# A change to a kernel

A Trainium2 kernel in raw Bass. Each change is traced through the code before it is run; then its result is given, and at the end why.

## The inputs

From the reference program:

~~~python
kernel_name = 'mk_gnn_resnorm_d2_gnn_r8_48f0ff'
~~~

The reference program's inputs, by name, type and shape:

~~~text
x: float32 [6250, 128]
src: int32 [206250]
dst: int32 [206250]
edge_attr_64: float32 [206250, 64]
L0_gnn_W_pre: float32 [320, 128]
L0_gnn_b_pre: float32 [128]
L0_gnn_W_post1: float32 [1664, 128]
L0_gnn_b_post1: float32 [128]
L0_gnn_W_post2: float32 [128, 128]
L0_gnn_b_post2: float32 [128]
L1_gnn_gcn_w: float32 [128, 128]
L1_gnn_gcn_b: float32 [128]
L1_gnn_gat_w: float32 [128, 256]
L1_gnn_att_src: float32 [2, 128]
L1_gnn_att_dst: float32 [2, 128]
L1_gnn_gat_b: float32 [128]
L1_gnn_ln_gamma: float32 [128]
L1_gnn_ln_beta: float32 [128]
~~~

## The kernel

This version passes the check below. Parts that the changes do not touch are left out, as marked.

~~~python
from contextlib import ExitStack
import concourse.bass as bass
from concourse import mybir
F32 = mybir.dt.float32
BF16 = mybir.dt.bfloat16
F16 = mybir.dt.float16
I32 = mybir.dt.int32
ALU = mybir.AluOpType
ACT = mybir.ActivationFunctionType
ds = bass.ds
N = 6250
E = 206250
NP = 6400
NB = NP // 128
CH = 512
NPR = (E + 2 * CH - 1) // (2 * CH)
NCH = 2 * NPR
EP = NCH * CH
COLS = EP // 128
W = 32
WB0 = 64
TMAX = 816
TJ = (TMAX + 127) // 128
TP = TJ * 128
TK = 2 * TMAX + 24
TLESS = 64
BIG = 1.0e30
# ... lines 28 to 32 left out
NW = ND * DW
# ... lines 34 to 41 left out
class Entry:
    def __init__(self, i, o):
        self.i, self.o = i, o
    def at(self, n=0):
        return self.i + (self.o + n)
    def slot(self, m):
        return self.o % m
    def uses(self, m, n=0):
        return (self.i + (self.o + m * (1 + n))) // m
    def first(self, m):
        return isinstance(self.i, int) and self.i + self.o < m
def pipeline(eng, T, U, D, stages):
    for i in range(D):
        for lag, f in stages:
            if i >= lag:
                f(Entry(i // U * U, i % U - lag))
    with eng.bass.Fori(D, T, U, engines=bass.OrderedEngineSet([eng.engine])) as i:
        for k in range(U):
            for lag, f in stages:
                f(Entry(i, k - lag))
    for k in range(D):
        for lag, f in stages:
            if k < lag:
                f(Entry(T, k - lag))
class Chain:
    def __init__(self, eng, sem):
        self.eng, self.sem, self.n = eng, sem, 0
# ... lines 69 to 76 left out
def build(nc, d, out, upto=99):
    with ExitStack() as top:
        def sem(name):
            return top.enter_context(nc.semaphore(name))
        def sbt(stack, name, shape, dt=F32):
            return stack.enter_context(nc.sbuf_tensor(name, shape, dt))
        def pst(stack, name, shape, dt=F32):
            return stack.enter_context(nc.psum_tensor(name, shape, dt))
# ... lines 85 to 94 left out
        XS = dram("XS", [NP, 128])
        RPD = dram("RPD", [NP])
        VL = dram("VL", [EP + 384, 2])
        WTD = dram("WTD", [2, NR * 128])
        TAB = dram("TAB", [NP, 130])
        ADT = dram("ADT", [NP, 2])
        DQ = dram("DQ", [3, NP])
        DEG = dram("DEG", [NP])
        acc = sbt(top, "acc", [128, 5, NP])
        baseF = sbt(top, "baseF", [128, TMAX + 16])
        tb = sbt(top, "tb", [128, 4 * CH], I32)
        ident = sbt(top, "ident", [128, 128])
        iotaW = sbt(top, "iotaW", [128, WB0])
        nid = sbt(top, "nid", [128, 1])
        ones = sbt(top, "ones", [128, 128])
# ... lines 110 to 112 left out
        s_sync = sem("s_sync")
        s_pad = sem("s_pad")
        l_gw = sem("l_gw")
        with ExitStack() as ph:
# ... lines 117 to 132 left out
            rowi = hl[0:1, :, 0:NCH + 1]
# ... lines 134 to 180 left out
            def _(e):
                e.memset(ident[:, :], 0.0).then_inc(p_c, 1)
                e.wait_ge(p_c, 1)
                e.affine_select(out=ident[:, :], in_=ident[:, :], compare_op=ALU.not_equal, fill=1.0,
                                base=0, pattern=[[-1, 128]], channel_multiplier=1).then_inc(p_c, 1)
                e.memset(ones[:, :], 1.0).then_inc(p_c, 1)
# ... lines 187 to 195 left out
                e.iota(odd[:, :], pattern=[[0, 1]], base=0, channel_multiplier=1).then_inc(p_c, 1)
                e.memset(bpre[:, :], 0.0).then_inc(p_c, 1)
                e.memset(vp[:, :], -1.0).then_inc(p_c, 1)
                e.memset(acc[:, 1:3, :], 0.0).then_inc(p_z, 1)
# ... lines 200 to 207 left out
                e.dma_start(tb[0:1, 0:2 * TMAX].rearrange("a (k n) -> a k n", k=2), TBI.rearrange("(a k n) -> a k n", a=1, k=2)[:, :, 0:TMAX]).then_inc(p_fin, 16)
                e.dma_start(baseF[:, 0:TMAX], TBF[0:TMAX].partition_broadcast(128)).then_inc(p_fin, 16)
                e.wait_ge(p_fin, 112)
            @blk.tensor
            def _(e):
                e.wait_ge(p_in, 48)
                e.wait_ge(p_c, 3)
                for b in range(NB):
# ... lines 216 to 222 left out
                    e.matmul(t[:, 128:256], ones[:, :], bpre[:, :], start=False, stop=True).then_inc(p_mm, 1)
# ... lines 224 to 230 left out
            def _(e):
# ... lines 232 to 235 left out
                def chunks(g):
                    n = min(128, NCH - g * 128)
                    e.dma_start(mc[0:n, g % 3, :, :], d["meta"][g * 128:g * 128 + n, :, :]).then_inc(p_mc[g], 16)
# ... lines 239 to 244 left out
                for k in range(8):
                    e.mul(acc[:, 3 + k // 4, k % 4 * 1600:(k % 4 + 1) * 1600], ones[:, 0:1].to_broadcast([128, 1600]), 0.0).then_inc(p_z, 1)
                for b in range(NB):
# ... lines 248 to 251 left out
                    e.copy(stg[:, g % 2, b % 5, :], pw[b % 4][:, 0:256]).then_inc(p_ev, 1)
                for g in range(4):
                    n = min(128, NCH - g * 128)
                    e.wait_ge(p_v, g + 1)
                    e.dma_start(VL[g * 128 * CH:(g * 128 + n) * CH, :].rearrange("(c x) k -> c x k", c=n),
# ... lines 257 to 267 left out
            def _(e):
                ch = Chain(e, p_d)
                R = lambda k: rows[0:1, k, 0:NCH]
                e.wait_ge(p_row, 32)
                ch(e.tensor_copy(R(1), rowi[0:1, 0, 0:NCH]))
                ch(e.tensor_copy(R(2), rowi[0:1, 1, 0:NCH]))
                ch(e.memset(R(6), 1.0))
                ch.sync()
                ch(e.tensor_tensor(rowi[0:1, 0, 0:NCH], R(2), R(1), ALU.subtract))
                ch.sync()
                ch(e.tensor_scalar(rowi[0:1, 1, 0:NCH], rowi[0:1, 0, 0:NCH], 5, None, ALU.arith_shift_right))
                ch.sync()
                Q = lambda k: rows[0:1, k, 0:NPR]
                ch(e.tensor_tensor(Q(3), rowi[0:1, 1, 0:NCH:2], rowi[0:1, 1, 1:NCH:2], ALU.max))
                ch.sync()
                ch(e.tensor_scalar(Q(4), Q(3), 2.0, 2.0, ALU.mult, ALU.add))
                ch.sync()
                ch(e.tensor_tensor_scan(Q(5), Q(6), Q(4), 0.0, ALU.mult, ALU.add))
                ch.sync()
                ch(e.tensor_tensor(Q(0), Q(5), Q(4), ALU.subtract))
                ch.sync()
                for k, m in ((0, 2), (1, 3)):
                    o = rowi[0:1, 0, k:k + 1]
                    ch(e.tensor_scalar(o, rows[0:1, 5, NPR - 1:NPR], float(2 ** m - 1), None, ALU.add))
                    ch.sync()
# ... lines 293 to 298 stand in the diff
                e.wait_ge(p_c, 9)
                ch(e.tensor_scalar(cols[:, 4:5], cols[:, 5:6], float(WB0), float(-WB0), ALU.is_ge, ALU.mult))
                ch.sync()
                ch(e.tensor_tensor(nid[:, :], cols[:, 5:6], cols[:, 4:5], ALU.add))
                ch(e.tensor_copy(ob[:, 0, 0:NPR], pb[0][:, 0:NPR]))
                ch(e.tensor_copy(pf[:, :], pb[1][:, 0:NCH]))
                ch(e.tensor_scalar(odd[:, :], odd[:, :], 1, None, ALU.bitwise_and))
                ch.sync()
                ch(e.tensor_copy(cols[:, 6:7], odd[:, :]))
                ch(e.tensor_tensor(tmp[:, 0, 0:NPR], pf[:, 1:NCH:2], pf[:, 0:NCH:2], ALU.subtract))
                ch.sync()
                ch(e.tensor_scalar(tmp[:, 0, 0:NPR], tmp[:, 0, 0:NPR], float(-W // 2), None, ALU.add))
                ch.sync()
                ch(e.scalar_tensor_tensor(ob[:, 1, 0:NPR], tmp[:, 0, 0:NPR], cols[:, 6:7], pf[:, 0:NCH:2],
                                          ALU.mult, ALU.add))
                ch.sync()
                for j in range(TJ):
                    t = tcol[:, j:j + 1]
                    ch(e.tensor_scalar(tmp[:, 0, 0:NPR], ob[:, 0, 0:NPR], t, None, ALU.is_le))
                    ch.sync()
                    ch(e.tensor_reduce(cols[:, 0:1], tmp[:, 0, 0:NPR], mybir.AxisListType.X, ALU.add))
# ... lines 320 to 324 left out
                    for k in range(2):
                        ch(e.tensor_tensor(tmp[:, 1, 0:NPR], tmp[:, 0, 0:NPR], ob[:, k, 0:NPR], ALU.mult))
                        ch.sync()
                        ch(e.tensor_reduce(cols[:, 1 + k:2 + k], tmp[:, 1, 0:NPR], mybir.AxisListType.X, ALU.add))
                        ch.sync()
                    ch(e.tensor_tensor(cols[:, 3:4], t, cols[:, 1:2], ALU.subtract))
                    ch.sync()
                    ch(e.tensor_scalar(cols[:, 4:5], cols[:, 3:4], float(W // 2), cols[:, 2:3], ALU.mult, ALU.add))
                    ch(e.tensor_scalar(tabf[:, 0, j:j + 1], tabf[:, 0, j:j + 1], 2.0, cols[:, 6:7], ALU.mult, ALU.add))
                    ch.sync()
                    ch(e.tensor_scalar(tabf[:, 1, j:j + 1], cols[:, 4:5], float(N), None, ALU.min))
# ... lines 336 to 343 left out
                ch(e.tensor_scalar(mk2[:, :], mk2[:, :], BIG, None, ALU.mult))
                ch(e.tensor_copy(dp[:, :].bitcast(F32), dn[:, :]))
                ch.raises(p_msk)
                for g in range(4):
                    n = min(128, NCH - g * 128)
# ... lines 349 to 355 left out
                    part = lambda a: a.rearrange("c (s p) -> c s p", s=4)
# ... lines 357 to 392 left out
def wait(e, s, v):
    if not isinstance(v, int) or v > 0:
        e.wait_ge(s, v)
def keep(e, regs, j, b):
    e.reg_mov(regs[j.slot(len(regs))], b)
    return b
def kept(e, regs, j):
    return e.snap(regs[j.slot(len(regs))], min_val=0, max_val=N)
def wait_sync(e, s, v, pad):
    e.wait_ge(s, v)
    e.sem_inc(pad, 1)
def load_T(e, tb, k):
    return e.value_load(tb[0:1, TK + k:TK + k + 1], min_val=NCH - TLESS, max_val=TMAX - TLESS) + TLESS
def chunk_of(e, tb, j):
    return e.value_load(tb[0:1, ds(j.at(), 1)], min_val=0, max_val=NCH - 1)
def pair_of(e, tb, j):
    return e.value_load(tb[0:1, ds(j.at(), 1)], min_val=0, max_val=NCH - 2)
def wait_pair(e, s, j, n):
    if j.o % 2 == 0:
        e.wait_ge(s[j.slot(4) // 2], n * j.uses(4))
def base_of(e, tb, j):
    return e.value_load(tb[0:1, ds(j.at() + TMAX, 1)], min_val=0, max_val=N)
def phase_l0(nc, d, v):
    sbt, pst = v["sbt"], v["pst"]
    used = []
    def sem(name):
        used.append(nc.alloc_semaphore(name=name))
        return used[-1]
    acc, baseF, tb = v["acc"], v["baseF"], v["tb"]
    ident, iotaW, nid, onesb = v["ident"], v["iotaW"], v["nid"], v["onesb"]
    Atab, Btab, MM, MD, DF = v["Atab"], v["Btab"], v["MM"], v["MD"], v["DF"]
    with ExitStack() as ph:
# ... lines 425 to 430 left out
        G = sbt(ph, "G", [128, 4, 4, 128])
# ... lines 432 to 452 left out
        l_g = [v["sem"](f"l_g{k}") for k in range(4)]
# ... lines 454 to 458 left out
        s_a1 = sem("l_a1")
# ... lines 460 to 462 left out
        s_t1 = sem("l_t1")
# ... lines 464 to 471 left out
        s_i = sem("l_i")
        s_pool = v["s_pool"]
        s_pad = v["s_pad"]
        s_sync = v["s_sync"]
        blk = ph.enter_context(nc.Block())
        U, D = 4, 8
        @blk.sync
        def _(e):
            for k in range(4):
                e.dma_start(WB[0:64, k, :], d["wpre"][256:320, :]).then_inc(l_we, 16)
            T = load_T(e, tb, 0)
            regs = [e.alloc_register(f"l_chunk{k}") for k in range(4)]
            def loads(j):
# ... lines 485 to 488 left out
                bases = base_of(e, tb, j), base_of(e, tb, o)
# ... lines 490 to 492 left out
                if not j.first(4):
                    wait_sync(e, l_g[k], 64 * j.uses(4, -1), s_sync)
                    wait_sync(e, l_g[k + 1], 64 * j.uses(4, -1), s_sync)
                e.dma_start(ms[:, two, :], d["meta"][ds(c, 2), :, 0:4].rearrange("a p s -> p a s")).then_inc(l_ms[r], 16)
                if not j.first(4):
                    wait_sync(e, s_p1, done, s_sync)
                e.dma_start(ZR[0:64, two, :].rearrange("p a n -> p (a n)"), d["eft"][:, ds(e0, 2 * CH)]).then_inc(l_in[r], 16)
                for h in range(2):
                    e.dma_start(WB[64:KW, k + h, :], Btab[ds(bases[h], W), :]).then_inc(l_in[r], 16)
                if not j.first(4):
                    wait_sync(e, s_zr, done, s_sync)
                e.dma_start(dstb[64:KW, two, :].rearrange("p a n -> p (a n)"),
                            DF[ds(e0, 2 * CH)].partition_broadcast(W)).then_inc(l_db[r], 16)
            def load_dst(j):
# ... lines 507 to 510 left out
                if not j.first(4):
                    wait_sync(e, s_oh, j.at(-2), s_sync)
                e.dma_start(md[:, k:k + 2, :], MD[ds(c, 2), :, 4:12].rearrange("a p s -> p a s")).then_inc(l_md[k // 2], 16)
            pipeline(e, T, U, D, [(0, loads), (2, load_dst)])
        @blk.gpsimd
        def _(e):
            T = load_T(e, tb, 0)
            def gather(j):
# ... lines 519 to 523 left out
                for s in range(4):
                    e.indirect_dma_start(G[:, k, s, :], None, Atab,
                                         bass.IndirectOffsetOnAxis(ap=ms[:, k, s:s + 1], axis=0)).then_inc(l_g[k], 16)
            pipeline(e, T, U, D, [(0, gather)])
        @blk.vector
        def _(e):
            e.memset(ST[:, :, :, :], 0.0).then_inc(s_i, 1)
            e.memset(SN[:, :, :, :], 0.0).then_inc(s_i, 1)
            halves = ident[:, :].rearrange("p (a h n) -> p a h n", a=2, h=2)
            e.tensor_tensor(I2[:, :, :], halves[:, :, 0, :], halves[:, :, 1, :], ALU.add).then_inc(s_i, 1)
            e.wait_ge(s_i, 3)
            T = load_T(e, tb, 0)
            def d1(j):
                k = j.slot(4)
                wait_pair(e, l_db, j, 16)
                e.tensor_scalar(ZR[64:KW, k, :], dstb[64:KW, k, :], baseF[64:KW, ds(j.at(), 1)], nid[64:KW, 0:1],
                                ALU.subtract, ALU.is_equal).then_inc(s_zr, 1)
            def d2(j):
                wait(e, s_p1, j.at(1))
                wait(e, l_g[j.slot(4)], 64 * j.uses(4))
                e.tensor_tensor(EE[:, j.slot(4), 1, :], Z[:, :],
                                G[:, j.slot(4), :, :].rearrange("p s f -> p (s f)"), ALU.add).then_inc(s_d2, 1)
# ... lines 546 to 564 left out
            regs = [e.alloc_register(f"l_base{k}") for k in range(4)]
            def base(j):
                keep(e, regs, j, base_of(e, tb, j))
            def d4(j, S, n, lo, turn, s_out):
                b = kept(e, regs, j)
                wait(e, s_t1, turn)
# ... lines 571 to 580 left out
        def _(e):
            T = load_T(e, tb, 0)
            def a1(j):
                q = j.slot(4)
                wait(e, s_d2, j.at(1))
                e.activation(EE[:, q, 0, :], EE[:, q, 1, :], ACT.Relu).then_inc(s_r, 1)
                wait(e, s_r, j.at(1))
                e.activation(EE[:, q, 1, :], EE[:, q, 0, :], ACT.Square).then_inc(s_sq, 1)
            def half(j):
                k = j.slot(4)
                wait(e, s_oh, j.at(1))
                e.copy(ohb[:, k, :, :], oh[:, k, 0:4, :]).then_inc(s_a1, 1)
            def masks(j):
# ... lines 594 to 600 left out
                e.dma_start(mm2[:, r, :, :], MM[:, ds(c * CH, 2 * CH)].partition_broadcast(128)).then_inc(l_m[r], 16)
            def back(j, a):
                q = j.slot(2)
                wait(e, s_p3[a], j.at(1))
                e.copy(BS[:, q, a, :], BK[a][:, :]).then_inc(s_a2[a], 1)
# ... lines 606 to 609 left out
            def e1(j):
                wait(e, s_p2, j.at(1))
                if j.first(1):
                    e.wait_ge(s_i, 3)
                if not j.first(2):
                    wait(e, s_t1, j.at(-1))
                q = j.slot(2)
                p = slice(2 * q * W, (2 * q + 2) * W)
                e.copy(SN[p, q, :, :], SS[p, 0:256].rearrange("p (a n) -> p a n", a=2)).then_inc(s_e1, 1)
            def e2(j):
                wait(e, s_p4, j.at(1))
                wait(e, s_t1, j.at(1))
                q = j.slot(2)
                p = slice(2 * (1 - q) * W, 2 * (2 - q) * W)
                e.copy(SN[p, q, :, :], SX[p, 0:256].rearrange("p (a n) -> p a n", a=2)).then_inc(s_e2, 1)
            pipeline(e, T, U, D, [(5, e1), (2, a1), (2, masks), (3, half), (5, a2a), (5, a2b), (6, e2)])
        @blk.tensor
        def _(e):
            e.wait_ge(l_we, 64)
            e.wait_ge(s_i, 3)
            T = load_T(e, tb, 0)
# ... lines 631 to 664 left out
            def t1(j):
                turn(j)
                wait(e, s_a1, j.at(1))
                for s in range(4):
                    mm = e.matmul(TT[:, W * j.slot(2):W * j.slot(2) + W], onesb[:, :], ohb[:, j.slot(4), s, :], start=(s == 0), stop=(s == 3))
                mm.then_inc(s_t1, 1)
            def t2(j):
                if j.o >= -2:
                    wait(e, s_e2, j.at(1))
                    wait(e, s_d4a, T)
                    wait(e, s_d4b, j.at())
                    halves(j).then_inc(s_t1, 1)
# ... lines 677 to 697 left out
def steps(n, stages, before=None):
# ... lines 699 to 712 left out
def phase_n1(nc, d, v):
    sbt, pst = v["sbt"], v["pst"]
    used = []
    def sem(name):
        used.append(nc.alloc_semaphore(name=name))
        return used[-1]
    acc, ident, ones, dinv = v["acc"], v["ident"], v["ones"], v["dinv"]
    iotaW, nid, RPD = v["iotaW"], v["nid"], v["RPD"]
    X1D, XS, DQ, DEG = v["X1D"], v["XS"], v["DQ"], v["DEG"]
    NG = len(GROUPS)
    with ExitStack() as ph:
# ... lines 724 to 786 left out
        def _(e):
            e.dma_start(DEG.rearrange("(a n) -> a n", a=1), acc[0:1, 0, :]).then_inc(s_dg, 16)
# ... lines 789 to 819 left out
        def _(e):
# ... lines 821 to 868 left out
            def a2(g):
                c, n, _ = cols(g)
                q = g % 2
                e.wait_ge(s_sq, g + 1)
                ch(e.scalar_tensor_tensor(std[:, q, 0:n], acc[:, 0, c], 1.0, std[:, q, 0:n], ALU.min, ALU.mult))
                ch.raises(s_a2)
# ... lines 875 to 925 left out
        def _(e):
# ... lines 927 to 937 left out
            def h(g):
# ... lines 939 to 945 left out
                e.activation(xb[:, q, 0:n], xt[:, g % 3, 0:n], ACT.Identity, bias=b2[:, 0:1], scale=2.0).then_inc(s_h, 1)
# ... lines 947 to 950 left out
            def k(g):
                c, n, _ = cols(g)
                e.wait_ge(s_s, g + 1)
                e.copy(acc[:, 1, c], XT[:, 0:n]).then_inc(s_k, 1)
            steps(NG, [(2, h), (4, rs), (6, k), (0, roots)])
        @blk.tensor
        def _(e):
            e.wait_ge(s_dv, 1)
            e.transpose(DG[:, 0:NB], nm[:, 3, :], ident[0:NB, 0:NB]).then_inc(s_tq, 1)
# ... lines 960 to 1007 left out
def phase_sum(nc, d, v):
    sbt, pst = v["sbt"], v["pst"]
    used = []
    def sem(name):
        used.append(nc.alloc_semaphore(name=name))
        return used[-1]
    acc, ident, iotaW = v["acc"], v["ident"], v["iotaW"]
    XS, RPD, VL, WTD, tb, baseF = v["XS"], v["RPD"], v["VL"], v["WTD"], v["tb"], v["baseF"]
    s_sync, s_pool = v["s_sync"], v["s_pool"]
    with ExitStack() as ph:
# ... lines 1018 to 1032 left out
        meta = sbt(ph, "metac", [128, 4, 12], I32)
        G = sbt(ph, "Gc", [128, 4, 4, 128])
# ... lines 1035 to 1037 left out
        S = [pst(ph, f"Sc{k}", [128, 512]) for k in range(2)]
# ... lines 1039 to 1041 left out
        before = rest[:, NB * DB:NB * DB + 4 * NR * RUN]
# ... lines 1043 to 1045 left out
        l_mt = [sem(f"c_mt{k}") for k in range(4)]
        l_g = [v["sem"](f"c_g{k}") for k in range(4)]
        l_r = v["sem"]("c_r")
# ... lines 1049 to 1089 left out
        def _(e):
# ... lines 1091 to 1100 left out
            def load(x):
                k = x.slot(4)
                c = e.value_load(tb[0:1, ds(nth(e, j0, x), 1)], min_val=0, max_val=NCH - 1)
                if not x.first(4):
                    wait_sync(e, l_g[k], 64 * x.uses(4, -1), s_sync)
                    wait_sync(e, s_oh, x.at(-3), s_sync)
                e.dma_start(meta[:, k, :], d["meta"][ds(c, 1), :, :].rearrange("a p s -> (a p) s")).then_inc(l_mt[k], 16)
# ... lines 1108 to 1117 left out
        def _(e):
# ... lines 1119 to 1124 left out
            def gather(x):
                k = x.slot(4)
                wait(e, l_mt[k], 16 * x.uses(4))
# ... lines 1128 to 1130 left out
                for s in range(4):
                    e.indirect_dma_start(G[:, k, s, :], None, XS,
                                         bass.IndirectOffsetOnAxis(ap=meta[:, k, s:s + 1], axis=0)).then_inc(l_g[k], 16)
            e.wait_ge(s_jt, 1)
            X = entries(e)
# ... lines 1136 to 1138 left out
            for g in range(NR):
                e.indirect_dma_start(R[:, g, :], None, VL,
                                     bass.IndirectOffsetOnAxis(ap=wi[:, g:g + 1], axis=0)).then_inc(l_r, 16)
# ... lines 1142 to 1147 left out
        def _(e):
            ch = Chain(e, s_v)
            lo, hi = rr[0:1, 0:NW], rr[0:1, 1:NW + 1]
# ... lines 1151 to 1195 left out
            j0, X = entry0(e), entries(e)
# ... lines 1197 to 1206 left out
            def onehot(x):
                k = x.slot(4)
                wait(e, l_mt[k], 16 * x.uses(4))
# ... lines 1210 to 1215 left out
            def add(x):
                b = e.value_load(tb[0:1, ds(nth(e, j0, x) + TMAX, 1)], min_val=0, max_val=N)
                wait(e, s_mm, x.at(1))
                if not x.first(1):
                    wait(e, s_ad, x.at())
                a = acc[:, 1, ds(b, W)]
                e.tensor_tensor(a, a, S[x.slot(2)][:, 0:W], ALU.add).then_inc(s_ad, 1)
# ... lines 1223 to 1253 left out
        def _(e):
# ... lines 1255 to 1262 left out
            def apart(w, k):
                wait(e, s_m2, w - 1)
                e.activation(away[:, k % 2, :], iotaD[:, 0:128], ACT.Abs, bias=VA[:, 1, 1, ds(w, 1)], scale=-1.0).then_inc(s_aw, 1)
            def onehot(w, k):
                wait(e, s_aw, w + 1)
                e.activation(O1[:, k % 4, 1, :], away[:, k % 2, :], ACT.Relu, bias=one, scale=-1.0).then_inc(s_m2, 1)
# ... lines 1269 to 1287 left out
        def _(e):
            e.sem_inc(s_ap, 2)
            e.wait_ge(s_jt, 1)
            X = entries(e)
# ... lines 1292 to 1297 left out
            def gathered(x):
                k, q = x.slot(4), x.slot(2)
                wait(e, s_oh, x.at(1))
                wait(e, l_g[k], 64 * x.uses(4))
# ... lines 1302 to 1345 left out
def phase_gcn(nc, d, v):
    sem, sbt, pst = v["sem"], v["sbt"], v["pst"]
    acc, ident, ones, dinv = v["acc"], v["ident"], v["ones"], v["dinv"]
    TAB, ADT = v["TAB"], v["ADT"]
    NG = len(GROUPS)
    with ExitStack() as ph:
        gw, gwT, at, gb, w = v["gw"], v["gwT"], v["at"], v["gb"], v["l_gw"]
# ... lines 1353 to 1360 left out
        lr = sbt(ph, "lr", [1, 2, 512])
# ... lines 1362 to 1386 left out
        def _(e):
            e.memset(acc[32:33, 3:5, :], 1.0).then_inc(s_one, 1)
# ... lines 1389 to 1431 left out
        def _(e):
# ... lines 1433 to 1467 left out
            def gg(g):
# ... lines 1469 to 1478 left out
                for h in range(2):
                    ch(e.tensor_tensor(acc[0:1, 3 + h, c], lr[0:1, h, 0:n], LR[h][0:1, 0:n], ALU.max))
                ch.raises(s_g)
            def first(g):
                f1(g)
                if g == 0:
                    e.wait_ge(s_pv, 1)
                    ch(e.tensor_copy(vv[:, 0:2, :].rearrange("p k h -> p (k h)"), PV[:, :]))
                    ch.sync()
                    ch(e.tensor_tensor(vv[:, 2, :], vv[:, 0, :], vv[:, 1, :], ALU.add))
                    ch.raises(s_vv)
            steps(NG, [(1, f2), (0, first), (3, gg)])
        @blk.scalar
        def _(e):
# ... lines 1493 to 1503 left out
            def c1(g):
                c, n, nb = cols(g)
                e.wait_ge(s_t, g + 1)
                for h in range(2):
                    i = e.copy(acc[:, 1 + h, c], HT[:, 0:n])
                i.then_inc(s_c1, 1)
            def scaled(g):
                _, n, _ = cols(g)
                e.wait_ge(s_ab, g + 1)
                if g >= 1:
                    e.wait_ge(s_g, g)
                for h in range(2):
                    i = e.mul(lr[0:1, h, 0:n], LR[h][0:1, 0:n], 0.2)
                i.then_inc(s_lr, 1)
            def store(g):
                c, n, nb = cols(g)
                q = g % 4
                e.wait_ge(s_g, g + 1)
                e.dma_start(TAB[c, :].rearrange("(b p) f -> p b f", p=128), ts[:, q, 0:nb, :]).then_inc(s_o[q], 16)
                e.dma_start(ADT[c, :].rearrange("(b p) f -> p b f", p=128), adt[:, q, 0:nb, :]).then_inc(s_o[q], 16)
# ... lines 1524 to 1559 stand in the diff
        s_t1 = sem("g_t1")
        s_mx = sem("g_mx")
        s_lt0 = sem("g_lt0")
# ... lines 1563 to 1569 stand in the diff
        s_lk = sem("g_lk")
        s_sc = sem("g_sc")
        s_t3 = sem("g_t3")
        s_nl = sem("g_nl")
        s_ex = sem("g_ex")
# ... lines 1575 to 1761 stand in the diff
    NG, NB, R = len(GROUPS), NP // 128, 3
    with ExitStack() as ph:
        gw = sbt(ph, "gw3", [128, 256])
        gb = sbt(ph, "gb3", [128, 3, 128])
        x1 = sbt(ph, "x13", [128, R, 4, 128])
        tt = sbt(ph, "tt3", [128, R, 4, 128])
        tu = sbt(ph, "tu3", [128, R, 4, 128])
        zz = sbt(ph, "zz3", [128, R, 4, 128])
        yy = sbt(ph, "yy3", [128, R, 4, 128])
        oo = sbt(ph, "oo3", [128, R, 4, 128])
        dt = sbt(ph, "dt3", [2 * NB, 128])
        rd = sbt(ph, "rd", [128, 2 * NB])
        bn = sbt(ph, "bn3", [128, 4, 6])
        mv = sbt(ph, "mv3", [128, 2, R, 4, 2])
        rs = sbt(ph, "rs3", [128, 2, R, 4])
        nm = sbt(ph, "nm3", [128, R, 4])
        H = [[pst(ph, f"H{h}{k}", [128, 512]) for k in range(2)] for h in range(2)]
        DN = pst(ph, "DN", [128, 512])
# ... lines 1780 to 1788 left out
        s_p = sem("o_p")
# ... lines 1790 to 1798 left out
        def cols(g):
            o, n = GROUPS[g]
            return slice(o, o + n), n, n // 128
# ... lines 1802 to 1805 left out
        def _(e):
            for h in range(2):
                e.dma_start(dt[h * NB:(h + 1) * NB, :], acc[32:33, 3 + h, :].rearrange("o (b p) -> o b p", p=128)).then_inc(s_den, 16)
# ... lines 1809 to 1816 left out
            def store(g):
# ... lines 1818 to 1824 left out
                else:
                    e.dma_start(out[c.start:N, :], oo[0:N - c.start, q, 0, :]).then_inc(s_o[q], 16)
# ... lines 1827 to 1830 left out
        def _(e):
            e.wait_ge(s_den, 32)
            e.transpose(DN[:, 0:2 * NB], dt[:, :], ident[0:2 * NB, 0:2 * NB]).then_inc(s_td, 1)
# ... lines 1834 to 1848 left out
        def _(e):
# ... lines 1850 to 1878 left out
            def stats0(g):
                e.wait_ge(s_p, g + 1)
# ... lines 1881 to 1904 left out
        def _(e):
            def mean(g):
# ... lines 1907 to 1909 left out
                e.tensor_tensor(tt[:, q, 0:nb, :], tt[:, q, 0:nb, :], tu[:, q, 0:nb, :], ALU.add).then_inc(s_p, 1)
# ... lines 1911 to 1919 left out
        def _(e):
            e.wait_ge(s_rd, 1)
            def head1(g):
                nb, q = cols(g)[2], g % R
                e.wait_ge(s_mm, g + 1)
                if g >= R:
                    e.wait_ge(s_p, g - R + 1)
# ... lines 1927 to 1996 left out
~~~

## The check

Each version is built for the chip and then run in the instruction-level simulator with its race detector on. The run must end, and the outputs must be finite and agree with the reference within bounds. A version can fail by a data race, a semaphore race, a deadlock, NaN or inf, wrong values, a read of memory that it has not written, or a refusal by the build. The simulator fills memory that was never written with NaN and refuses most reads of bytes that still belong to an earlier tile. The race detector takes semaphore waits and drains, with what follows from them, as order. Queue order serves between TensorE's matmuls and transposes, except in the row-tile case below; on another engine it does not order a compute instruction's write after an earlier compute instruction's read, whatever the distance. It also counts as data races, when nothing orders them, two engines on one PSUM bank and 32-partition quadrant, reads included; two matmuls from different row tiles of one tiling mode into one bank and quadrant; and two Pool instructions in which different Q7 cores both read or both write the same 16 partitions, the cores being counted from each operand's start partition. A wait on an engine's compute instruction covers its earlier compute instructions. Most reads of SBUF or PSUM bytes last written under another tensor's name are refused, padding included.

## Change 1, to the kernel above

~~~diff
--- before.py
+++ after.py
@@ -293,6 +293,7 @@
                     ch(e.tensor_scalar(o, o, m, m, ALU.arith_shift_right, ALU.arith_shift_left))
                     ch.sync()
                     ch(e.tensor_scalar(tb[0:1, TK + k:TK + k + 1], o, float(-TLESS), None, ALU.add))
+                ch(e.tensor_scalar(tb[0:1, TK + 2:TK + 3], rowi[0:1, 0, 1:2], 0.5, float(-TLESS // 2), ALU.mult, ALU.add))
                 ch.sync()
                 e.engine_nop().then_inc(p_rw, 1)
                 e.wait_ge(p_bc, 2)
@@ -1524,36 +1525,37 @@
             steps(NG, [(4, store), (2, c1), (1, h), (0, r), (3, scaled)])
             for k in range(4):
                 e.wait_ge(s_o[k], 32 * len(range(k, NG, 4)))
+def load_pairs(e, tb):
+    return e.value_load(tb[0:1, TK + 2:TK + 3], min_val=(NCH - TLESS) // 2, max_val=(TMAX - TLESS) // 2) + TLESS // 2
 def phase_gat(nc, d, v):
     sem, sbt, pst = v["sem"], v["sbt"], v["pst"]
     acc, baseF, tb, iotaW = v["acc"], v["baseF"], v["tb"], v["iotaW"]
     ident, ones, TAB, ADT = v["ident"], v["ones"], v["TAB"], v["ADT"]
     with ExitStack() as ph:
-        meta = sbt(ph, "metat", [128, 8, 12], I32)
-        G = sbt(ph, "Gt", [128, 8, 4, 130])
-        ad = sbt(ph, "ad", [128, 8, 1])
-        iob = sbt(ph, "iobt", [128, 2, W])
-        neq = sbt(ph, "neqt", [128, 2, 4, W])
-        M = sbt(ph, "M", [128, 2, 4, W, 2])
-        i2 = sbt(ph, "i2", [128, 2 * W])
-        lr = sbt(ph, "lrt", [1, 2, 2 * W])
-        TE = sbt(ph, "TE", [128, 2, 256])
-        EX = sbt(ph, "EX", [128, 2, 256])
-        P = sbt(ph, "P", [128, 2, 256])
+        meta = sbt(ph, "metat", [128, 4, 2, 12], I32)
+        G = sbt(ph, "Gt", [128, 4, 4, 2, 130])
+        ad = sbt(ph, "ad", [128, 4, 1])
+        iob = sbt(ph, "iobt", [128, 2, 2, W])
+        neq = sbt(ph, "neqt", [128, 2, 4, 2, W])
+        M = sbt(ph, "M", [128, 2, 4, 2, W, 2])
+        TE = sbt(ph, "TE", [128, 2, CH])
+        EX = sbt(ph, "EX", [128, 2, CH])
+        P = sbt(ph, "P", [128, 2, CH])
+        US = sbt(ph, "US", [128, 2, 128])
         lt = sbt(ph, "lt", [128, 2, 3])
-        ln = sbt(ph, "ln", [1, 2, 2, 2 * W])
-        df = sbt(ph, "df", [1, 2, 2 * W])
-        sc = sbt(ph, "sc", [1, 4, 2 * W])
+        ln = sbt(ph, "ln", [1, 2, 4 * W])
+        df = sbt(ph, "df", [1, 2, 4 * W])
+        sc = sbt(ph, "sc", [1, 4, 4 * W])
         nl = sbt(ph, "nl", [128, 2, 1])
         dsum = sbt(ph, "dsum", [128, 4, 1])
         neg = sbt(ph, "neg", [1, 1])
         MT = [pst(ph, f"MT{k}", [128, CH]) for k in range(2)]
-        LT = pst(ph, "LT", [128, 512])
-        NL = pst(ph, "NL", [128, 512])
         PT = [pst(ph, f"PT{k}", [128, CH]) for k in range(2)]
-        SR = [pst(ph, f"SR{k}", [128, 512]) for k in range(2)]
+        UU = pst(ph, "UU", [128, 512])
+        RW = pst(ph, "RW", [128, 512])
+        FR = [pst(ph, f"FR{k}", [128, 512]) for k in range(2)]
         l_mt = [sem(f"g_mt{k}") for k in range(4)]
-        l_g = [sem(f"g_g{k}") for k in range(8)]
+        l_g = [sem(f"g_g{k}") for k in range(4)]
         s_iob = sem("g_iob")
         s_nq = sem("g_nq")
         s_m = sem("g_m")
@@ -1563,7 +1565,6 @@
         s_lt = sem("g_lt")
         s_a1 = sem("g_a1")
         s_t2 = sem("g_t2")
-        s_ln = sem("g_ln")
         s_l1 = sem("g_l1")
         s_df = sem("g_df")
         s_st = sem("g_st")
@@ -1575,187 +1576,190 @@
         s_t4 = sem("g_t4")
         s_p = sem("g_p")
         s_t5 = sem("g_t5")
+        s_us = sem("g_us")
+        s_t6 = sem("g_t6")
         s_u1 = sem("g_u1")
         s_u = sem("g_u")
         s_i = sem("g_i")
         s_pool = v["s_pool"]
         s_sync = v["s_sync"]
         blk = ph.enter_context(nc.Block())
-        U, D = 8, 8
+        U, D = 4, 8
+        def base(e, j, h):
+            return e.value_load(tb[0:1, ds(j.at() * 2 + (TMAX + h), 1)], min_val=0, max_val=N)
         @blk.sync
         def _(e):
-            T = load_T(e, tb, 1)
+            T = load_pairs(e, tb)
             def load(j):
-                if j.o % 2:
-                    return
-                k = j.slot(8)
-                c = pair_of(e, tb, j)
-                bases = base_of(e, tb, j), base_of(e, tb, Entry(j.i, j.o + 1))
-                if not j.first(8):
-                    wait_sync(e, s_a1, j.at(-6), s_sync)
-                    wait_sync(e, s_lt0, j.at(-6), s_sync)
-                e.dma_start(meta[:, k:k + 2, :], d["meta"][ds(c, 2), :, :].rearrange("a p s -> p a s")).then_inc(l_mt[k // 2], 16)
+                k = j.slot(4)
+                c = e.value_load(tb[0:1, ds(j.at() * 2, 1)], min_val=0, max_val=NCH - 2)
+                bases = base(e, j, 0), base(e, j, 1)
+                if not j.first(4):
+                    wait_sync(e, s_a1, j.at(-3), s_sync)
+                    wait_sync(e, s_lt0, j.at(-3), s_sync)
+                e.dma_start(meta[:, k, :, :], d["meta"][ds(c, 2), :, :].rearrange("a p s -> p a s")).then_inc(l_mt[k], 16)
                 for h in range(2):
-                    e.dma_start(ad[:, k + h, :], ADT[ds(bases[h], W), :].rearrange("(a n) h -> a (n h)", a=1).to_broadcast([2, 2 * W])).then_inc(l_mt[k // 2], 16)
+                    e.dma_start(ad[64 * h:64 * h + 64, k, :], ADT[ds(bases[h], W), :].rearrange("n (h a) -> (n h) a", a=1)).then_inc(l_mt[k], 16)
             pipeline(e, T, U, D, [(0, load)])
         @blk.gpsimd
         def _(e):
-            T = load_T(e, tb, 1)
+            T = load_pairs(e, tb)
             def gather(j):
-                k = j.slot(8)
-                if j.o % 2 == 0:
-                    wait(e, l_mt[k // 2], 48 * j.uses(8))
-                if not j.first(8):
-                    wait(e, s_t5, j.at(-7))
+                k = j.slot(4)
+                wait(e, l_mt[k], 48 * j.uses(4))
+                if not j.first(4):
+                    wait(e, s_t5, j.at(-3))
                 e.sem_inc(s_pool, 1)
-                for s in range(4):
-                    e.indirect_dma_start(G[:, k, s, :], None, TAB,
-                                         bass.IndirectOffsetOnAxis(ap=meta[:, k, s:s + 1], axis=0)).then_inc(l_g[k], 16)
+                for h in range(2):
+                    for s in range(4):
+                        e.indirect_dma_start(G[:, k, s, h, :], None, TAB,
+                                             bass.IndirectOffsetOnAxis(ap=meta[:, k, h, s:s + 1], axis=0)).then_inc(l_g[k], 16)
             pipeline(e, T, U, D, [(0, gather)])
         @blk.vector
         def _(e):
             e.memset(neg[:, :], -1.0).then_inc(s_i, 1)
-            e.tensor_tensor(i2[:, :], ident[:, 0:2 * W], ident[:, 2 * W:4 * W], ALU.add).then_inc(s_i, 1)
-            T = load_T(e, tb, 1)
-            base = {}
-            regs = [e.alloc_register(f"g_base{k}") for k in range(8)]
+            T = load_pairs(e, tb)
+            regs = [[e.alloc_register(f"g_base{k}{h}") for k in range(4)] for h in range(2)]
             L = lambda b: acc[0:1, 3:5, ds(b, W)]
-            UD = lambda b: ((slice(0, 128), acc[:, 1:3, ds(b, W)], 0), (slice(32, 33), acc[32:33, 3:5, ds(b, W)], 4 * W))
-            sr = lambda j, p, o: SR[j.slot(2)][p, o:o + 2 * W].rearrange("p (n h) -> p h n", h=2)
+            row = lambda t, q, h: t[:, q, 64 * h:64 * h + 64].rearrange("p (n h) -> p h n", h=2)
             def window(j):
-                q = j.slot(2)
-                e.tensor_scalar(iob[:, q, :], iotaW[:, 0:W], baseF[:, ds(j.at(), 1)], None, ALU.add).then_inc(s_iob, 1)
+                e.tensor_tensor(iob[:, j.slot(2), :, :], iotaW[:, 0:W].unsqueeze(1).to_broadcast([128, 2, W]),
+                                baseF[:, ds(j.at() * 2, 2)].unsqueeze(2).to_broadcast([128, 2, W]), ALU.add).then_inc(s_iob, 1)
             def outside(j):
-                k, q = j.slot(8), j.slot(2)
-                if j.o % 2 == 0:
-                    wait(e, l_mt[k // 2], 48 * j.uses(8))
+                k, q = j.slot(4), j.slot(2)
+                wait(e, l_mt[k], 48 * j.uses(4))
                 wait(e, s_iob, j.at(1))
-                e.tensor_tensor(neq[:, q, :, :], iob[:, q:q + 1, :].to_broadcast([128, 4, W]),
-                                meta[:, k, 4:8].unsqueeze(2).to_broadcast([128, 4, W]),
+                e.tensor_tensor(neq[:, q, :, :, :], iob[:, q:q + 1, :, :].to_broadcast([128, 4, 2, W]),
+                                meta[:, k, :, 4:8].rearrange("p a s -> p s a").unsqueeze(3).to_broadcast([128, 4, 2, W]),
                                 ALU.not_equal).then_inc(s_nq, 1)
             def masked(j):
-                k, q = j.slot(8), j.slot(2)
-                wait(e, l_g[k], 64 * j.uses(8))
+                k, q = j.slot(4), j.slot(2)
+                wait(e, l_g[k], 128 * j.uses(4))
                 wait(e, s_nq, j.at(1))
                 for h in range(2):
-                    i = e.scalar_tensor_tensor(M[:, q, :, :, h], neq[:, q, :, :], -BIG,
-                                               G[:, k, :, 128 + h:129 + h].to_broadcast([128, 4, W]),
+                    i = e.scalar_tensor_tensor(M[:, q, :, :, :, h].rearrange("p s a n -> p (s a) n"),
+                                               neq[:, q, :, :, :].rearrange("p s a n -> p (s a) n"), -BIG,
+                                               G[:, k, :, :, 128 + h:129 + h].rearrange("p s a c -> p (s a) c").to_broadcast([128, 8, W]),
                                                ALU.mult, ALU.add)
                 i.then_inc(s_m, 1)
             def highest(j):
-                q = j.slot(2)
+                k, q = j.slot(4), j.slot(2)
                 wait(e, s_t1, j.at(1))
-                e.tensor_reduce(lt[:, q, 0:1], MT[q][:, 0:256], mybir.AxisListType.X, ALU.max).then_inc(s_mx, 1)
-            def score(j):
-                k, q = j.slot(8), j.slot(2)
+                e.tensor_reduce(lt[:, q, 0:1], MT[q][:, :], mybir.AxisListType.X, ALU.max).then_inc(s_mx, 1)
                 wait(e, s_mx, j.at(1))
                 e.tensor_tensor(lt[:, q, 1:2], lt[:, q, 0:1], ad[:, k, :], ALU.add).then_inc(s_lt0, 1)
-            def leak_score(j):
-                q = j.slot(2)
                 wait(e, s_lt0, j.at(1))
                 e.scalar_tensor_tensor(lt[:, q, 2:3], lt[:, q, 1:2], 0.2, lt[:, q, 1:2], ALU.mult, ALU.max).then_inc(s_lt, 1)
-            def new_max(j):
+            def maxima(j):
                 q = j.slot(2)
-                base[0] = keep(e, regs, j, base_of(e, tb, j))
+                bases = [keep(e, regs[h], j, base(e, j, h)) for h in range(2)]
                 wait(e, s_t2, j.at(1))
-                if not j.first(1):
-                    wait(e, s_st, j.at())
-                e.tensor_tensor(lr[:, q, :].rearrange("p (n h) -> p h n", h=2), L(base[0]),
-                                LT[0:1, 0:2 * W].rearrange("p (n h) -> p h n", h=2), ALU.max).then_inc(s_l1, 1)
-                wait(e, s_l1, j.at(1))
-                e.tensor_tensor(ln[:, q, :, :], lr[:, q, :].unsqueeze(1).to_broadcast([1, 2, 2 * W]),
-                                LT[0:1, 2 * W:4 * W].unsqueeze(1).to_broadcast([1, 2, 2 * W]), ALU.max).then_inc(s_ln, 1)
-            def step_max(j):
-                q = j.slot(2)
-                wait(e, s_ln, j.at(1))
-                e.tensor_tensor(df[:, q, :].rearrange("p (n h) -> p h n", h=2), L(base[0]),
-                                ln[:, q, 0, :].rearrange("p (n h) -> p h n", h=2), ALU.subtract).then_inc(s_df, 1)
+                wait(e, s_st, j.at() * 2)
+                for h in range(2):
+                    new = RW[0:1, 64 * h:64 * h + 64].rearrange("p (n h) -> p h n", h=2)
+                    if h:
+                        wait(e, s_st, j.at() * 2 + 1)
+                    e.tensor_tensor(row(ln, q, h), L(bases[h]), new, ALU.max).then_inc(s_l1, 1)
+                    wait(e, s_l1, j.at() * 2 + (h + 1))
+                    e.tensor_tensor(row(df, q, h), L(bases[h]), row(ln, q, h), ALU.subtract).then_inc(s_df, 1)
+                    wait(e, s_df, j.at() * 2 + (h + 1))
+                    e.tensor_tensor(L(bases[h]), L(bases[h]), new, ALU.max).then_inc(s_st, 1)
             def leak(j):
                 q = j.slot(2)
                 wait(e, s_a1, j.at(1))
                 e.scalar_tensor_tensor(TE[:, q, :], TE[:, q, :], 0.2, TE[:, q, :], ALU.mult, ALU.max).then_inc(s_lk, 1)
-            def rescale(j):
-                base[1] = kept(e, regs, j)
-                wait(e, s_t5, j.at(1))
-                if not j.first(1):
-                    wait(e, s_u, j.at())
-                for p, a, o in UD(base[1]):
-                    i = e.tensor_tensor(a, a, sr(j, p, 2 * W), ALU.mult)
-                i.then_inc(s_u1, 1)
-            def add(j):
-                wait(e, s_u1, j.at(1))
-                for p, a, o in UD(base[1]):
-                    i = e.tensor_tensor(a, a, sr(j, p, o), ALU.add)
-                i.then_inc(s_u, 1)
-            pipeline(e, T, U, D, [(1, window), (3, leak), (1, outside), (2, highest), (1, masked), (2, score),
-                                  (7, rescale), (2, leak_score), (7, add), (3, new_max), (3, step_max)])
+            def update(j):
+                q = j.slot(2)
+                bases = [kept(e, regs[h], j) for h in range(2)]
+                wait(e, s_t6, j.at(1))
+                for h in range(2):
+                    b = bases[h]
+                    part = lambda p, o: FR[q][p, o + 64 * h:o + 64 * h + 64].rearrange("p (n h) -> p h n", h=2)
+                    wait(e, s_u, j.at() * 2 + h)
+                    for p, lo, to in ((slice(0, 128), 1, 0), (slice(32, 33), 3, 256)):
+                        a = acc[p, lo:lo + 2, ds(b, W)]
+                        i = e.tensor_tensor(a, a, part(p, 128), ALU.mult)
+                    i.then_inc(s_u1, 1)
+                    wait(e, s_u1, j.at() * 2 + (h + 1))
+                    for p, lo, to in ((slice(0, 128), 1, 0), (slice(32, 33), 3, 256)):
+                        a = acc[p, lo:lo + 2, ds(b, W)]
+                        i = e.tensor_tensor(a, a, part(p, to), ALU.add)
+                    i.then_inc(s_u, 1)
+            pipeline(e, T, U, D, [(2, maxima), (1, window), (1, outside), (2, leak), (1, masked), (4, update), (1, highest)])
         @blk.scalar
         def _(e):
-            T = load_T(e, tb, 1)
-            def a1(j):
-                k, q = j.slot(8), j.slot(2)
+            T = load_pairs(e, tb)
+            def scores(j):
+                k, q = j.slot(4), j.slot(2)
                 wait(e, s_mx, j.at(1))
+                wait(e, l_mt[k], 48 * j.uses(4))
                 if not j.first(2):
                     wait(e, s_ex, j.at(-1))
-                e.activation(TE[:, q, :], MT[q][:, 0:256], ACT.Identity, bias=ad[:, k, 0:1]).then_inc(s_a1, 1)
-            def a2(j):
-                wait(e, s_df, j.at(1))
+                e.activation(TE[:, q, :], MT[q][:, :], ACT.Identity, bias=ad[:, k, 0:1]).then_inc(s_a1, 1)
+            def factors(j):
+                wait(e, s_df, j.at(1) * 2)
                 e.activation(sc[:, j.slot(4), :], df[:, j.slot(2), :], ACT.Exp).then_inc(s_sc, 1)
-            def keep_max(j):
-                b = base_of(e, tb, j)
-                e.copy(acc[0:1, 3:5, ds(b, W)], ln[:, j.slot(2), 0, :].rearrange("p (n h) -> p h n", h=2)).then_inc(s_st, 1)
-            def a3(j):
+            def weights(j):
                 q = j.slot(2)
                 wait(e, s_t3, j.at(1))
-                e.copy(nl[:, q, :], NL[:, 0:1]).then_inc(s_nl, 1)
+                e.copy(nl[:, q, :], RW[:, 128:129]).then_inc(s_nl, 1)
                 wait(e, s_lk, j.at(1))
                 wait(e, s_nl, j.at(1))
                 e.activation(EX[:, q, :], TE[:, q, :], ACT.Exp, bias=nl[:, q, 0:1],
                              accum_out=dsum[:, j.slot(4), :]).then_inc(s_ex, 1)
-            def a4(j):
+            def turned(j):
                 q = j.slot(2)
                 wait(e, s_t4, j.at(1))
-                e.copy(P[:, q, :], PT[q][:, 0:256]).then_inc(s_p, 1)
-            pipeline(e, T, U, D, [(5, a4), (4, a3), (2, a1), (3, a2), (3, keep_max)])
+                e.copy(P[:, q, :], PT[q][:, :]).then_inc(s_p, 1)
+            def sums(j):
+                wait(e, s_t5, j.at(1))
+                e.copy(US[:, j.slot(2), :], UU[:, 0:128]).then_inc(s_us, 1)
+            pipeline(e, T, U, D, [(3, turned), (2, factors), (2, weights), (3, sums), (1, scores)])
         @blk.tensor
         def _(e):
-            e.wait_ge(s_i, 2)
-            T = load_T(e, tb, 1)
+            e.wait_ge(s_i, 1)
+            T = load_pairs(e, tb)
             def t1(j):
                 q = j.slot(2)
                 wait(e, s_m, j.at(1))
                 if not j.first(2):
                     wait(e, s_a1, j.at(-1))
-                for s in range(2):
+                for s in range(4):
                     m = e.transpose(MT[q][:, s * 128:(s + 1) * 128],
-                                    M[:, q, 2 * s:2 * s + 2, :, :].rearrange("p s n h -> p (s n h)"), ident[:, :])
+                                    M[:, q, s, :, :, :].rearrange("p a n h -> p (a n h)"), ident[:, :])
                 m.then_inc(s_t1, 1)
             def t2(j):
                 wait(e, s_lt, j.at(1))
-                e.transpose(LT[0:1, 0:4 * W], lt[:, j.slot(2), 2:3], ident[:, :]).then_inc(s_t2, 1)
+                wait(e, s_nl, j.at())
+                e.transpose(RW[0:1, 0:128], lt[:, j.slot(2), 2:3], ident[:, :]).then_inc(s_t2, 1)
             def t3(j):
-                wait(e, s_ln, j.at(1))
-                e.matmul(NL[:, 0:1], ln[:, j.slot(2), :, :].rearrange("p s n -> p (s n)"), neg[:, :],
-                         start=True, stop=True).then_inc(s_t3, 1)
+                wait(e, s_st, j.at(1) * 2)
+                e.matmul(RW[:, 128:129], ln[:, j.slot(2), :], neg[:, :], start=True, stop=True).then_inc(s_t3, 1)
             def t4(j):
                 q = j.slot(2)
                 wait(e, s_ex, j.at(1))
-                for s in range(2):
+                for s in range(4):
                     m = e.transpose(PT[q][:, s * 128:(s + 1) * 128], EX[:, q, s * 128:(s + 1) * 128], ident[:, :])
                 m.then_inc(s_t4, 1)
             def t5(j):
-                k, q = j.slot(8), j.slot(2)
+                k, q = j.slot(4), j.slot(2)
                 wait(e, s_p, j.at(1))
+                wait(e, s_us, j.at())
+                for s in range(4):
+                    for h in range(2):
+                        m = e.matmul(UU[64 * h:64 * h + 64, 0:128], P[:, q, s * 128 + 64 * h:s * 128 + 64 * h + 64], G[:, k, s, h, 0:128],
+                                     start=(s == 0), stop=(s == 3))
+                m.then_inc(s_t5, 1)
+            def t6(j):
+                k, q = j.slot(4), j.slot(2)
+                wait(e, s_us, j.at(1))
                 if not j.first(2):
-                    wait(e, s_u, j.at(-1))
-                e.matmul(SR[q][:, 2 * W:4 * W], ones[0:1, :], sc[:, j.slot(4), :], start=True, stop=True)
-                e.matmul(SR[q][0:64, 4 * W:6 * W], dsum[:, j.slot(4), :].to_broadcast([128, 64]), i2[:, :],
-                         start=True, stop=True)
-                for s in range(4):
-                    m = e.matmul(SR[q][:, 0:2 * W], G[:, k, s, 0:128], P[:, q, s * 2 * W:(s + 1) * 2 * W],
-                                 start=(s == 0), stop=(s == 3))
-                m.then_inc(s_t5, 1)
-            pipeline(e, T, U, D, [(6, t5), (4, t4), (1, t1), (3, t3), (2, t2)])
+                    wait(e, s_u, j.at(-1) * 2)
+                e.transpose(FR[q][:, 0:128], US[:, q, :], ident[:, :])
+                e.matmul(FR[q][:, 128:256], ones[0:1, :], sc[:, k, :], start=True, stop=True)
+                e.matmul(FR[q][0:64, 256:384], dsum[:, k, :].to_broadcast([128, 64]), ident[:, :],
+                         start=True, stop=True).then_inc(s_t6, 1)
+            pipeline(e, T, U, D, [(2, t2), (3, t5), (2, t3), (1, t1), (2, t4), (3, t6)])
 def phase_n3(nc, d, v, out):
     sem, sbt, pst = v["sem"], v["sbt"], v["pst"]
     acc, ident, X1D = v["acc"], v["ident"], v["X1D"]
~~~

### Trace

1. Hunks in order.
- Prologue: DVE writes `tb[0, TK+2]` = 0.5·`rowi[0,0,1]` − 32.
- `load_pairs`, and new shapes: `meta`, `G`, `ad` get 4 slots of a pair; `M`, `TE`, `EX`, `P` double; `US` is new; PSUM `LT`, `NL`, `SR` become `UU`, `RW`, `FR[0..1]`.
- `s_ln` goes; `s_us`, `s_t6` come.
- Sync and Pool load one pair per entry; U = 4.
- DVE: merged `highest`, new `maxima` and `update`.
- ACT: `keep_max` goes; `sums` is new.
- PE: t1 and t4 do four transposes, t2 and t3 share `RW`, t5 writes `UU`, t6 writes `FR`.

2. Pair count. `o` for k = 1 is `rowi[0,0,1:2]`, a multiple of 8 after the shifts, with a `ch.sync()` before the old `tb` write, so the new read follows it. The half is a multiple of 4 = U, and (T−8)/4 is whole. NCH = 404; bounds 170..376, plus 32 gives 202..408. The largest index is 2·407+816+1 = 1631, below TK = 1656.

3. Space and operands. PSUM holds MT 2, PT 2, UU, RW, FR 2: 8 banks of 8. SBUF: `G` stays 16,640 B; `M`, `TE`, `EX`, `P` grow 2,048 B each and `US` adds 1,024 B; the total cannot be formed. All new access patterns have at most three free dims, and each DVE op has at most one PSUM input. `UU[64:128]` starts at partition 64, a legal column tile.

4. Order per trip n.
- PE: t2(n−2), t5(n−3), t3(n−2), t1(n−1), t4(n−2), t6(n−3).
- DVE: maxima(n−2), window, outside(n−1), leak(n−2), masked(n−1), update(n−4), highest(n−1).
- ACT: turned(n−3), factors(n−2), weights(n−2), sums(n−3), scores(n−1).

5. Is there a wait cycle? Trip 5: t2(3) needs highest(3) and `s_nl` ≥ 3, both from trip 4. maxima(3) needs t2(3); t5(2) needs turned(2), which needs t4(2) of trip 4; t3(3) needs `s_st` ≥ 8 from maxima(3). masked(4) needs gather(4), which needs `s_t5` ≥ 1, raised in trip 3. weights(3) needs t3(3) and leak(3); t1(4) needs masked(4); t4(3) needs weights(3); t6(2) needs sums(2) and `s_u` ≥ 2 from update(0) of trip 4; highest(4) needs t1(4). Every need points backward. load(4) needs `s_a1`, `s_lt0` ≥ 1 from trip 1. Counts agree: `l_mt` 3×16 = 48, `l_g` 8×16 = 128.

6. Bank `RW`, three engines, quadrant 0.
- t2(j) against ACT's `nl` copy (j−1): `wait(e, s_nl, j.at())`. That copy waited `s_t3`, and t3(j−1) waited `s_st` ≥ 2j, so DVE's reads are covered too.
- maxima(j) reads after `s_t2` ≥ j+1, hence after the ACT copy.
- t3(j) waits `s_st` ≥ 2(j+1), the last DVE read; the copy waits `s_t3`.
t2 and t3 have different contraction sizes (128 and 1), and t3 follows t2 through DVE's semaphores. The bank is serialised.

7. Bank `MT[q]`. scores(j) waits `s_mx` ≥ j+1, the only DVE read. t1(j+2) waits `s_a1` ≥ j+1. highest(j+2) follows t1(j+2). No overlap remains.

8. Bank `PT[q]`. t4(j) must follow turned(j−2): t5(j−1), earlier on PE in the same trip, waited `s_p` ≥ j, and t4 itself waits `s_ex` ≥ j+1 from a later ACT instruction. turned(j) overwriting `P[q]` follows `s_t4` ≥ j+1, a PE instruction later than t5(j−2).

9. Bank `UU`. t5(j) waits `s_us` ≥ j; sums(j) waits `s_t5`. Two accumulation groups interleave, both with `start=(s == 0)`. Does the second clear the first's bits? The Trainium skill, PSUM — Partial Sum Buffer, limits the cleared region to the quadrants written: h = 0 covers quadrants 0–1, h = 1 quadrants 2–3, so they are independent. `US[q]`: sums(j) waits `s_t5` ≥ j+1, and t6(j−2) is issued a trip before t5(j).

10. Bank `FR[q]`. t6(j) waits `s_u` ≥ 2(j−1), the end of update(j−2); update waits `s_t6`. Three `start` writes hit disjoint columns and nothing accumulates. The K = 1 matmul sits in row tile 0 beside full-array matmuls, as one row origin, so the check's "different row tiles of one tiling mode" does not describe them. t6 has no wait on `s_sc`: `s_us` ≥ j+1 comes from sums(j), later on ACT than factors(j) and weights(j), which covers `sc` and `dsum`. factors(j+4) overwrites `sc` after `s_df` ← `s_t2` ≥ j+5, later on PE than t6(j).

11. DVE same-engine hazards.
- `iob[q]`: window(j) against outside(j−2): masked(j−1) waited `s_nq` ≥ j.
- `neq[q]`: outside(j) against masked(j−2): highest(j−1) waited `s_t1`, and t1 waited `s_m`.
- `M[q]`: masked(j) against t1(j−2): the same `s_t1` wait.
- `lt[q]`: maxima(j−1) waited `s_t2` ≥ j before highest(j).
- `ln[q]`: t2(j) is later on PE than t3(j−2). `df[q]`: t2(j) waited `s_nl` ≥ j, after factors(j−1).
- `L`: the write waits `s_df`, and each half waits `s_st`, so overlapping windows are sequential. update does the same with `s_u1` and `s_u`, each raised by the second instruction of its pair.
- `regs`: keep at lag 2, kept at lag 4, 4 slots.

12. ACT hazards. `TE[q]`: `s_ex` ≥ j−1. `EX[q]` against t4(j−2): `s_t3` ≥ j+1 is later on PE. `nl[q]` against exp(j−2): scores(j), one trip earlier, waited `s_ex` ≥ j−1. `dsum[k]` against t6(j−4): again `s_t3`.

13. DMA reuse. load(j) overwrites `meta[k]`, read by outside(j−4) and the gathers: `s_lt0` ≥ j−3 is a later DVE instruction, and masked(j−4) waited `l_g`. `ad[k]` is covered by `s_a1` and `s_lt0`. The same chain puts the earlier waits on `l_mt[k]` (Pool, DVE, ACT) before the next increments. gather(j) waits `s_t5` ≥ j−3, downstream of masked(j−4), the only waiter on `l_g`. Waits such as `s_st` ≥ 0 inside `Fori` do not arise, since i ≥ 8.

14. Values. `M` free order (a, n, h) puts partition 64a+2n+h in `MT`, matching `ad[64h:64h+64]` from `ADT` flattened (n h). Columns are (s, edge), so one max covers four sub-blocks. `PT` block s is [edge, (a n h)], and t5 pairs columns 64h.. with `G[:, k, s, h]`. `FR[:, 0:128]` is [feature, (a n h)], the scale is at 128, the denominator at 256 on partitions 0–63, read at 32. Half 1 is scaled by exp(L − ln) taken after half 0's max is stored, and update applies the halves in that order. `pair_of` at even j in the old code equals `tb[2j]` here, so the chunks agree. The ADT load is 64 partitions of 4 bytes, contiguous on the DRAM side.

15. Weighing. No fault was found that the printed lines force. Remaining doubts are the builder's treatment of `j.at() * 2` expressions and eight DVE registers plus loads, and SBUF growth of about 10 KiB. The riskiest new access is the shared bank `RW`, closed by `wait(e, s_nl, j.at())` in t2 and `wait(e, s_st, j.at(1) * 2)` in t3. The version is expected to pass.

Verdict before the run: it passes the check (chance of passing: 66 in 100).

### Result

The version passed the check. It also gave the right result on a Trainium2 chip.

## Why change 1 passed

A near version failed with a data race:

~~~text
PsumBankConflict: PSUM bank conflict (core 0): Activation READ(MT0) and the earlier DVE READ(MT0) both use PSUM bank 0, partitions 0-31, and nothing orders them: the earlier instruction is DVE instruction #6239 and engine Activation is only synchronized with DVE instructions through #6238.
Prior Instruction I-11921 : DVE TensorReduce wait:S[g_t1]>=1 out=[dt.float32@lt_set:[[6, 128], [1, 1]]] in=[dt.float32@MT0_set:[[512, 128], [1, 512]]] op=AluOpType.max axis=AxisListType.X  update:S[g_mx]++1
[cut]
~~~

From that version to this one:

~~~diff
--- before.py
+++ after.py
@@ -1671,7 +1671,8 @@
             def update(j):
                 q = j.slot(2)
+                bases = [kept(e, regs[h], j) for h in range(2)]
                 wait(e, s_t6, j.at(1))
                 for h in range(2):
-                    b = kept(e, regs[h], j)
+                    b = bases[h]
                     part = lambda p, o: FR[q][p, o + 64 * h:o + 64 * h + 64].rearrange("p (n h) -> p h n", h=2)
                     wait(e, s_u, j.at() * 2 + h)
@@ -1691,5 +1692,5 @@
             def scores(j):
                 k, q = j.slot(4), j.slot(2)
-                wait(e, s_t1, j.at(1))
+                wait(e, s_mx, j.at(1))
                 wait(e, l_mt[k], 48 * j.uses(4))
                 if not j.first(2):
@@ -1730,7 +1731,8 @@
             def t2(j):
                 wait(e, s_lt, j.at(1))
+                wait(e, s_nl, j.at())
                 e.transpose(RW[0:1, 0:128], lt[:, j.slot(2), 2:3], ident[:, :]).then_inc(s_t2, 1)
             def t3(j):
-                wait(e, s_l1, j.at(1) * 2)
+                wait(e, s_st, j.at(1) * 2)
                 e.matmul(RW[:, 128:129], ln[:, j.slot(2), :], neg[:, :], start=True, stop=True).then_inc(s_t3, 1)
             def t4(j):
~~~

The place that broke in the near version was bank `MT[q]`, which t1 writes and two engines read: DVE's `tensor_reduce` in `highest` and ACT's `activation` in `scores`. The message names that pair, Activation READ(MT0) against the earlier DVE TensorReduce, which waits `g_t1` ≥ 1 and raises `g_mx`. In the near version `scores` had `wait(e, s_t1, j.at(1))`, the same condition as `highest`, so the end of t1(0) released both readers and nothing ordered ACT after the reduce: it was synchronized through #6238 and the reduce is #6239.

The rule comes from the check and from the Trainium skill, PSUM — Partial Sum Buffer: two engines on one bank and 32-partition quadrant collide, reads against reads included, and colliding readers mostly get wrong data on the chip. Message and skill page agree.

This version has `wait(e, s_mx, j.at(1))` in `scores`. `s_mx` is attached to the reduce, DVE's only read of `MT[q]`, and the reduce waited `s_t1`, so one wait covers both t1 and DVE. The old `a1` carried the same wait. The next writer, t1(j+2), has `wait(e, s_a1, j.at(-1))`, which is `s_a1` ≥ j+1.

The waits on `s_nl` in t2 and `s_st` in t3 order the three engines on bank `RW` in the same way; their removal alone is not run.

The trace in hindsight. No step's conclusion is found false; in step 9, t6(j−2) is issued two trips before t5(j), not one, since both have lag 3, which leaves its point standing. Step 7 decided it: it closed `MT[q]` with `s_mx` ≥ j+1, the wait the near version lacked. Step 15 ranked `RW` as riskiest; step 6's two closing waits also differ in the near version, but the message names `MT0`, and a conflict on `RW` is not run. The pass settles the doubts of step 15: the build accepted `j.at() * 2`, the eight DVE registers and the SBUF growth. Step 10's reading of row tiles on `FR[q]` was an interpretation of the check's wording, which the pass supports. Step 14 took `ADT`'s contents on trust: the lines that fill `adt` are left out.

To carry over. When DVE and ACT both read one PSUM bank and quadrant, check that the second reader is ordered after the first, by a wait on the first reader's semaphore or through a chain of waits; where both wait on the same producing matmul alone, it releases both at once. After stages are merged or banks are shared, list every engine on each bank and find the wait between each pair, reads included.
